# A change to a kernel

A Trainium2 kernel in Tile for eight cores. Each change is traced through the code before it is run; then its result is given, and at the end why.

## The inputs

From the reference program:

~~~python
kernel_name = 'mk_flamingo_gated_d1_seqx_r4_44239e'
~~~

The reference program's inputs, by name, type and shape, before any split over the cores:

~~~text
x: bfloat16 [16, 128, 256]
ctx_1024: bfloat16 [16, 128, 256]
g_xattn: bfloat16 [1]
g_ffn: bfloat16 [1]
L0_ffn_router_w: bfloat16 [256, 8]
L0_ffn_w1: bfloat16 [8, 256, 1024]
L0_ffn_b1: bfloat16 [8, 1024]
L0_ffn_w2: bfloat16 [8, 1024, 256]
L0_ffn_b2: bfloat16 [8, 256]
~~~

## The kernel

This version passes the check below.

~~~python
import numpy as np
import ml_dtypes
import concourse.bass as bass
import concourse.tile as tile
from concourse import libnrt, mybir
BF = mybir.dt.bfloat16
F32 = mybir.dt.float32
U32 = mybir.dt.uint32
I32 = mybir.dt.int32
ACTF = mybir.ActivationFunctionType
ALU = mybir.AluOpType
P = 128
D = 256
S = 128
NB = 2
E = 8
H = 1024
HC = 8
C = 64
BIG = 256.0
EPS = 1e-5
CORES = ("core_a", "core_b", "hbm")
def input_shard_spec():
    return {"x": (CORES, None, None), "ctx_1024": (CORES, None, None)}
def _tables():
    heads, hd = 16, 16
    half = hd // 2
    gam = 1.0 - np.exp(np.linspace(np.log(1.0 / 32.0), np.log(1.0 / 512.0), heads))
    base = (np.arange(0, hd, 2, dtype=np.float64) + 0.4 * hd) / (1.4 * hd)
    pos = np.arange(S, dtype=np.float64)
    scale = base[None, :] ** (pos / 512.0)[:, None]
    inv = 1.0 / 10000.0 ** (np.arange(half, dtype=np.float64) / half)
    ang = pos[:, None] * inv[None, :]
    sgn = np.tile(np.array([-1.0, 1.0]), half)
    dec = gam[None, :] ** (pos - 64.0)[:, None]
    out = []
    for down in (True, False):
        sc = 1.0 / scale if down else scale
        dc = 1.0 / dec if down else dec
        cos = np.repeat(np.cos(ang) * sc, 2, axis=-1)
        sin = np.repeat(np.sin(ang) * sc, 2, axis=-1) * sgn[None, :]
        out.append((dc[:, :, None] * cos[:, None, :]).reshape(S, D))
        out.append((dc[:, :, None] * sin[:, None, :]).reshape(S, D))
    return out
def _bf(a):
    return np.ascontiguousarray(a.astype(np.float32)).astype(ml_dtypes.bfloat16)
def _pack(cols):
    off, pos, parts = {}, 0, []
    for k, v in cols.items():
        off[k] = (pos, v.shape[1])
        parts.append(v)
        pos += v.shape[1]
        if pos % 2:
            parts.append(np.zeros((P, 1)))
            pos += 1
    return np.concatenate(parts, axis=1), off
def _consts():
    p = np.arange(P)
    ml = p % 64
    a = {}
    a["ident"] = np.eye(P)
    ev = ((p // 16) % 2 == 0).astype(np.float64)[:, None]
    a["even"] = np.concatenate([ev, 1.0 - ev], axis=1)
    a["causal"] = (ml[:, None] <= np.arange(64)[None, :]).astype(np.float64)
    a["bdiag"] = (p[:, None] // 16 == p[None, :] // 16).astype(np.float64)
    b = {}
    b["tri"] = (p[:, None] < p[None, :]).astype(np.float64) - BIG * np.eye(P)
    b["iota8"] = np.tile(np.arange(E, dtype=np.float64)[None, :], (P, 1))
    return _pack(a), _pack(b)
def kernel(tc, ins, outs):
    nc = tc.nc
    (ca, offa), (cb, offb) = _consts()
    tabs = _tables()
    tk_dram = nc.inline_tensor(_bf(np.concatenate(tabs[0:2], axis=1)), name="rope_k")
    ca = np.concatenate([ca] + tabs[2:4], axis=1)
    ca_dram = nc.inline_tensor(_bf(ca), name="const_a")
    cb_dram = nc.inline_tensor(_bf(cb), name="const_b")
    with tc.sbuf_pool(name="sb", bufs=1) as sb:
        fin = [sb.tile([P, D], BF, name=f"fin{b}") for b in range(NB)]
        every = [sb.tile([P, 8, D], BF, name=f"every{b}") for b in range(NB)]
        rx = [sb.tile([P, 8, 2 * C], BF, name=f"rx{b}") for b in range(NB)]
        yr = [sb.tile([P, 2, 8, C], BF, name=f"yr{b}") for b in range(NB)]
        crx = sb.tile([1, 8, NB], I32, name="crx")
        shared = [t[:] for t in (*every, *rx, *yr, crx)]
        with tc.collective(replica_groups=[list(range(8))], shared_outs=shared, sems=9) as cc:
            with tc.manual_schedule():
                _compute(tc, cc, sb, ins, fin, rx, yr, crx, offa, offb, ca, cb, tk_dram, ca_dram, cb_dram)
            _gather(tc, cc, outs[0], fin, every)
def _gather(tc, cc, out, fin, every):
    nc = tc.nc
    sems = cc.sems[5:9]
    ov = out.rearrange("(r b) s d -> b s r d", r=8)
    for arm in tc.SwitchCoreId([mybir.EngineType.Pool, mybir.EngineType.SP], n=256):
        me = arm.logical % 8
        phys = [libnrt.logical_to_physical_core_id(arm.logical - me + r, arm.node_id_4, trn_type="TRN2") for r in range(8)]
        assert phys[me] == arm.pa.phys
        mask = [libnrt.get_dma_mask_from_physical(p, phys[0]) for p in phys]
        full = max(bin(m).count("1") for m in mask)
        far = [int(bin(m).count("1") < full) for m in mask]
        if me == 0:
            for b in range(NB):
                nc.sync.dma_start(out=ov[b, :, 0, :], in_=fin[b][:])
            for b in range(NB):
                for f in (1, 0):
                    rs_ = [r for r in range(1, 8) if far[r] == f]
                    lo, hi = rs_[0], rs_[-1] + 1
                    assert rs_ == list(range(lo, hi))
                    cc.wait_inc(sems[2 * f + b], sum(bin(mask[r]).count("1") for r in rs_), acquire=[every[b][:, lo:hi, :]])
                    nc.sync.dma_start(out=ov[b, :, lo:hi, :], in_=every[b][:, lo:hi, :])
        else:
            pa = libnrt.PhysicalAddress.from_phys(phys[0], node_id=arm.node_id_4)
            for b in range(NB):
                cc.remote_dma(every[b][:, me, :], fin[b][:], remote_sem=sems[2 * far[me] + b], pid=pa.pnc, routing_id=pa.rid,
                              dma_engine_mask=mask[me])
def _compute(tc, cc, sb, ins, fin, rx, yr, crx, offa, offb, ca, cb, tk_dram, ca_dram, cb_dram):
    nc = tc.nc
    x, ctx = ins["x"], ins["ctx_1024"]
    xs = sb.tile([P, NB, D], BF, name="xs")
    nc.sync.dma_start(out=xs[:], in_=x.rearrange("b s d -> s b d"))
    tk = sb.tile([P, 2, D], BF, name="tk")
    nc.scalar.dma_start(out=tk[:], in_=tk_dram[:].rearrange("p (a d) -> p a d", a=2))
    gx = sb.tile([P, 2], BF, name="gx")
    cx = sb.tile([P, NB, D], BF, name="cx")
    nc.sync.dma_start(out=cx[:], in_=ctx.rearrange("b s d -> s b d"))
    nc.scalar.dma_start(out=gx[:, 0:1], in_=ins["g_xattn"].rearrange("(o n) -> o n", o=1).to_broadcast([P, 1]))
    cat = sb.tile([P, ca.shape[1]], BF, name="cat")
    tq = cat[:, ca.shape[1] - 2 * D:].rearrange("p (a d) -> p a d", a=2)
    nc.sync.dma_start(out=cat[:], in_=ca_dram[:])
    wr = sb.tile([P, 2, E], BF, name="wr")
    b1r = sb.tile([P, P], BF, name="b1r")
    cbt = sb.tile([P, cb.shape[1]], BF, name="cbt")
    nc.vector.memset(b1r[64:128, :], 0.0)
    nc.gpsimd.dma_start(out=wr[:], in_=ins["L0_ffn_router_w"].rearrange("(c p) e -> p c e", p=P))
    nc.gpsimd.dma_start(out=cbt[:], in_=cb_dram[:])
    nc.scalar.dma_start(out=gx[:, 1:2], in_=ins["g_ffn"].rearrange("(o n) -> o n", o=1).to_broadcast([P, 1]))
    nc.gpsimd.dma_start(out=b1r[0:64, :], in_=ins["L0_ffn_b1"].rearrange("e (c p) -> (e c) p", p=P))
    nc.gpsimd.dma_start(out=b1r[64:80, :], in_=ins["L0_ffn_b2"].rearrange("e (c p) -> (e c) p", p=P))
    mine_p = nc.gpsimd.partition_id()
    mine = nc.sync.partition_id()
    w1 = sb.tile([P, 2, H], BF, name="w1")
    w2 = sb.tile([P, HC, D], BF, name="w2")
    nc.sync.dma_start(out=w1[:], in_=ins["L0_ffn_w1"][bass.ds(mine, 1)].rearrange("o (c p) h -> p (o c) h", p=P))
    nc.sync.dma_start(out=w2[:], in_=ins["L0_ffn_w2"][bass.ds(mine, 1)].rearrange("o (c p) d -> p (o c) d", p=P))
    def cv(k):
        if k in offa:
            o, n = offa[k]
            return cat[:, o:o + n]
        o, n = offb[k]
        return cbt[:, o:o + n]
    nc.scalar.preload_act_table(ACTF.Gelu)
    ones = sb.tile([P, P], BF, name="ones")
    iotac = sb.tile([P, C], BF, name="iotac")
    dum = sb.tile([P, P], BF, name="dum")
    nc.vector.memset(dum[:], 0.0)
    mhalf = sb.tile([P, NB], F32, name="mhalf")
    nc.vector.memset(mhalf[:], -0.5)
    nc.vector.memset(ones[:], 1.0)
    hT = [sb.tile([P, HC, 8, C], BF, name=f"hT{b}") for b in range(NB)]
    yT = [sb.tile([P, 8, 2, C], BF, name=f"yT{b}") for b in range(NB)]
    def spin(bank, n, w=512):
        for _ in range(n):
            nc.tensor.matmul(bank[:, 0:w], lhsT=dum[:], rhs=dum[:, 0:1].to_broadcast([P, w]), start=True, stop=True, skip_group_check=True)
    tg = sb.tile([P, 2], F32, name="tg")
    nc.scalar.activation(tg[:, 0:1], gx[:, 0:1], ACTF.Tanh)
    bst = sb.tile([P, NB, 6], F32, name="bst")
    mv = sb.tile([P, NB, 2], F32, name="mv")
    rs = sb.tile([P, NB], F32, name="rs")
    ve = sb.tile([P, NB], F32, name="ve")
    rsg = sb.tile([P, NB], F32, name="rsg")
    for b in range(NB):
        nc.vector.bn_stats(bst[:, b, :], xs[:, b, :])
    for b in range(NB):
        nc.vector.bn_aggr(mv[:, b, :], bst[:, b, :])
    nc.vector.tensor_scalar(ve[:], mv[:, :, 1], EPS, None, ALU.add)
    nc.gpsimd.tensor_tensor(rs[:], ve[:], mhalf[:], ALU.pow)
    nc.gpsimd.tensor_tensor(rsg[:], rs[:], tg[:, 0:1].to_broadcast([P, NB]), ALU.mult)
    ev = sb.tile([P, 2], F32, name="ev")
    nc.gpsimd.tensor_copy(ev[:], cv("even"))
    nc.gpsimd.iota(iotac[:], pattern=[[1, C]], base=-int(BIG), channel_multiplier=0, allow_small_or_imprecise_dtypes=True)
    def pairs(ap):
        return ap.rearrange("p (i two) -> p i two", two=2)
    def rope(pr, src, tab, b):
        nc.vector.tensor_tensor(pr[b][:, 0, :], src, tab[:, 0, :], ALU.mult)
        nc.vector.tensor_tensor(pairs(pr[b][:, 1, :]), pairs(src)[:, :, ::-1], pairs(tab[:, 1, :]), ALU.mult)
    kp = [sb.tile([P, 2, D], BF, name=f"kp{b}") for b in range(NB)]
    qp = [sb.tile([P, 2, D], BF, name=f"qp{b}") for b in range(NB)]
    xc = [sb.tile([P, D], BF, name=f"xc{b}") for b in range(NB)]
    for b in range(NB):
        rope(kp, cx[:, b, :], tk, b)
    for b in range(NB):
        nc.vector.tensor_scalar(xc[b][:], xs[:, b, :], mv[:, b, 0:1], rsg[:, b:b + 1], ALU.subtract, ALU.mult)
    for b in range(NB):
        rope(qp, xc[b][:], tq, b)
    kT = sb.tile([P, 4, P], BF, name="kT")
    qT = [sb.tile([P, 2, 2, P], BF, name=f"qT{b}") for b in range(NB)]
    sm = [[sb.tile([P, 4, 64], BF, name=f"sm{b}{r}") for r in range(4)] for b in range(NB)]
    stt = sb.tile([P, 4, P], BF, name="stt")
    x1 = [sb.tile([P, D], BF, name=f"x1_{b}") for b in range(NB)]
    bst2 = sb.tile([P, NB, 6], F32, name="bst2")
    mv2 = sb.tile([P, NB, 2], F32, name="mv2")
    rs2 = sb.tile([P, NB], F32, name="rs2")
    ve2 = sb.tile([P, NB], F32, name="ve2")
    whl = sb.tile([P, 2, 2, E], BF, name="whl")
    with tc.psum_pool(name="psa", bufs=1) as psa:
        def bank(k, w=512):
            return psa.tile([P, w], F32, name=k, tag="s", bufs=4)
        o = [psa.tile([P, D], F32, name=f"o{b}", tag=f"o{b}") for b in range(NB)]
        def tp(k, shape, nm, dt=F32):
            return psa.tile(shape, dt, name=nm, tag=f"tp{k}")
        def turn(dst, pr, c):
            cs = slice(c * P, (c + 1) * P)
            nc.tensor.matmul(dst, lhsT=pr[:, 0, cs], rhs=cv("ident"), start=True, stop=False)
            nc.tensor.matmul(dst, lhsT=pr[:, 1, cs], rhs=cv("ident"), start=False, stop=True)
        spin(bank("wet"), 8)
        tpk = psa.tile([P, 4, P], F32, name="tpk", tag="s", bufs=4)
        for b in range(NB):
            for c in range(2):
                turn(tpk[:, 2 * b + c, :], kp[b], c)
        nc.scalar.copy(kT[:], tpk[:])
        st = psa.tile([P, 4, P], F32, name="st", tag="s", bufs=4)
        for b in range(NB):
            for c in range(2):
                cs = slice(c * P, (c + 1) * P)
                nc.tensor.matmul(st[:, 2 * b + c, :], lhsT=kp[b][0:64, 0, cs], rhs=cx[0:64, b, cs], start=True, stop=False)
                nc.tensor.matmul(st[:, 2 * b + c, :], lhsT=kp[b][0:64, 1, cs], rhs=cx[0:64, b, cs], start=False, stop=True)
        nc.vector.tensor_tensor(stt[:], st[:], cv("bdiag").unsqueeze(1).to_broadcast([P, 4, P]), ALU.mult)
        tpq = [tp(b, [P, 2, P], f"tpq{b}") for b in range(NB)]
        for b in range(NB):
            for c in range(2):
                turn(tpq[b][:, c, :], qp[b], c)
        for b in range(NB):
            nc.tensor.matmul(o[b][:], lhsT=cv("ident"), rhs=xs[:, b, :], start=True, stop=False, skip_group_check=True)
        wm = psa.tile([P, E], F32, name="wm", tag="s", bufs=4)
        for c in range(2):
            nc.tensor.matmul(wm[:], lhsT=ones, rhs=wr[:, c, :], start=(c == 0), stop=(c == 1))
        for par in range(2):
            nc.scalar.activation(qT[0][:, :, par, :], tpq[0][:], ACTF.Copy, scale=ev[:, par:par + 1])
        nc.vector.tensor_scalar(qT[1][:, :, 1, :], tpq[1][:], ev[:, 1:2], None, ALU.mult)
        nc.scalar.activation(qT[1][:, :, 0, :], tpq[1][:], ACTF.Copy, scale=ev[:, 0:1])
        for t in range(2):
            nc.gpsimd.memset(yT[t][:], 0.0)
        b1T = sb.tile([P, P], F32, name="b1T")
        wmm = sb.tile([P, E], F32, name="wmm")
        wcf = sb.tile([P, 2, E], F32, name="wcf")
        nc.scalar.activation(wmm[:], wm[:], ACTF.Copy, scale=1.0 / D)
        nc.scalar.activation(tg[:, 1:2], gx[:, 1:2], ACTF.Tanh)
        spin(bank("wet"), 4)
        sps = [[None] * 4 for _ in range(NB)]
        def score(b, r):
            if b == 1 and r < 2:
                sps[b][r] = tp(r, [P, 4, 64], f"sps{b}{r}")
            else:
                sps[b][r] = psa.tile([P, 4, 64], F32, name=f"sps{b}{r}", tag="s", bufs=4)
            for c in range(2):
                for blk in range(2):
                    nc.tensor.matmul(
                        sps[b][r][64 * blk:64 * blk + 64, 2 * c:2 * c + 2, :],
                        lhsT=kT[32 * r:32 * r + 32, 2 * b + c, 64 * blk:64 * blk + 64],
                        rhs=qT[b][32 * r:32 * r + 32, c, :, 64 * blk:64 * blk + 64],
                        start=True, stop=True)
        def past(b):
            for c in range(2):
                for par in range(2):
                    nc.tensor.matmul(o[b][64:128, c * P:(c + 1) * P], lhsT=qT[b][:, c, par, 64:128], rhs=stt[:, 2 * b + c, :],
                                     start=False, stop=False, skip_group_check=True)
        for r in range(4):
            score(0, r)
        for r in range(2):
            score(1, r)
        past(0)
        past(1)
        for r in range(2, 4):
            score(1, r)
        cau = cv("causal").unsqueeze(1).to_broadcast([P, 4, 64])
        for b, r in ((0, 1), (0, 2), (1, 0), (1, 1), (1, 2)):
            nc.scalar.copy(sm[b][r][:], sps[b][r][:])
        for b, r in ((0, 0), (0, 3)):
            nc.vector.tensor_tensor(sm[b][r][:], sps[b][r][:], cau, ALU.mult)
        nc.gpsimd.tensor_tensor(sm[0][1][:], sm[0][1][:], cau, ALU.mult)
        nc.vector.tensor_tensor(sm[0][2][:], sm[0][2][:], cau, ALU.mult)
        nc.vector.tensor_tensor(sm[1][0][:], sm[1][0][:], cau, ALU.mult)
        nc.vector.tensor_tensor(sm[1][3][:], sps[1][3][:], cau, ALU.mult)
        nc.gpsimd.tensor_tensor(sm[1][1][:, 0:2, :], sm[1][1][:, 0:2, :], cau[:, 0:2, :], ALU.mult)
        nc.vector.tensor_tensor(sm[1][2][:], sm[1][2][:], cau, ALU.mult)
        nc.vector.tensor_tensor(sm[1][1][:, 2:4, :], sm[1][1][:, 2:4, :], cau[:, 2:4, :], ALU.mult)
        def attend(b, rows):
            for r in rows:
                for c in range(2):
                    for par in range(2):
                        h = c * 8 + r * 2 + par
                        for blk in range(2):
                            nc.tensor.matmul(
                                o[b][64 * blk:64 * blk + 64, h * 16:h * 16 + 16],
                                lhsT=sm[b][r][64 * blk:64 * blk + 64, 2 * c + par, :],
                                rhs=cx[64 * blk:64 * blk + 64, b, h * 16:h * 16 + 16],
                                start=False, stop=True, skip_group_check=True)
        nc.gpsimd.tensor_tensor(wcf[:], wr[:], wmm[:].unsqueeze(1).to_broadcast([P, 2, E]), ALU.subtract)
        nc.gpsimd.tensor_copy(whl[:, 0, :, :], wcf[:])
        nc.gpsimd.tensor_tensor(whl[:, 1, :, :], wcf[:], whl[:, 0, :, :], ALU.subtract)
        attend(0, (0, 3, 2, 1))
        xtp, x1T = [None] * NB, [None] * NB
        nc.scalar.copy(x1[0][:], o[0][:])
        attend(1, (0, 3))
        nc.vector.bn_stats(bst2[:, 0, :], x1[0][:])
        def turn_x1(b):
            xtp[b] = tp(b, [P, 2, P], f"xtp{b}", BF)
            x1T[b] = sb.tile([P, 2, P], BF, name=f"x1T{b}")
            for c in range(2):
                nc.tensor.transpose(xtp[b][:, c, :], x1[b][:, c * P:(c + 1) * P], cv("ident"))
            nc.scalar.copy(x1T[b][:], xtp[b][:])
        attend(1, (2, 1))
        nc.scalar.copy(x1[1][:], o[1][:])
        spin(bank("wet"), 1)
        turn_x1(0)
        spin(bank("wet"), 1, 384)
        nc.vector.bn_aggr(mv2[:, 0, :], bst2[:, 0, :])
        nc.vector.bn_stats(bst2[:, 1, :], x1[1][:])
        turn_x1(1)
        b1p = psa.tile([P, P], BF, name="b1p", tag="s", bufs=4)
        nc.tensor.transpose(b1p[:], b1r[:], cv("ident"))
        nc.scalar.copy(b1T[:], b1p[:])
        bown = sb.tile([P, HC + 2], F32, name="bown")
        nc.gpsimd.tensor_copy(bown[:, 0:HC], b1T[:, bass.ds(mine_p * HC, HC)])
        nc.gpsimd.tensor_copy(bown[:, HC:HC + 2], b1T[:, bass.ds(mine_p * 2 + E * HC, 2)])
        spin(bank("wet"), 1)
        nc.vector.bn_aggr(mv2[:, 1, :], bst2[:, 1, :])
        nc.vector.tensor_scalar(ve2[:], mv2[:, :, 1], EPS, None, ALU.add)
        ngm = sb.tile([P, 1], F32, name="ngm")
        nc.gpsimd.tensor_scalar(ngm[:], mv2[:, 1, 0:1], -1.0, None, ALU.mult)
        nc.gpsimd.tensor_tensor(rs2[:], ve2[:], mhalf[:], ALU.pow)
        xn = [sb.tile([P, D], BF, name=f"xn{b}") for b in range(NB)]
        lg = [tp(0, [P, E], "lg0"), psa.tile([P, E], F32, name="lg1", tag="s", bufs=4)]
        for b in range(NB):
            k = 0
            for c in range(2):
                for hl in range(2):
                    nc.tensor.matmul(lg[b][:], lhsT=x1T[b][:, c, :], rhs=whl[:, hl, c, :], start=(k == 0), stop=(k == 3))
                    k += 1
        ops = [psa.tile([P, D], F32, name=f"ops{b}", tag=f"o{b}") for b in range(NB)]
        for b in range(NB):
            nc.tensor.matmul(ops[b][:], lhsT=cv("ident"), rhs=x1[b][:], start=True, stop=False, skip_group_check=True)
        spin(bank("wet"), 2)
        m8 = sb.tile([P, NB, 8], F32, name="m8")
        i8 = sb.tile([P, NB, 8], U32, name="i8")
        def top(b):
            nc.vector.max(m8[:, b, :], lg[b][:])
            nc.vector.max_index(i8[:, b, :], m8[:, b, :], lg[b][:])
        s12 = sb.tile([P, NB, 2, E], BF, name="s12")
        rk = [tp(1, [P, E], "rk0"), psa.tile([P, E], F32, name="rk1", tag="s", bufs=4)]
        for b in range(NB):
            top(b)
            nc.vector.tensor_tensor(s12[:, b], cv("iota8").unsqueeze(1).to_broadcast([P, 2, E]),
                                    i8[:, b, 0:2].unsqueeze(2).to_broadcast([P, 2, E]), ALU.is_equal)
            for k in range(2):
                nc.tensor.matmul(rk[b][:], lhsT=cv("tri"), rhs=s12[:, b, k, :], start=(k == 0), stop=(k == 1))
        ct = psa.tile([1, NB, E], F32, name="ct", tag="s", bufs=4)
        for k in range(2):
            nc.tensor.matmul(ct[:], lhsT=ones[:, 0:1], rhs=s12[:, :, k, :], start=(k == 0), stop=(k == 1))
        spin(bank("wet"), 2)
        nmr = sb.tile([P, 1], F32, name="nmr")
        nc.gpsimd.tensor_tensor(nmr[:], ngm[:], rs2[:, 1:2], ALU.mult)
        nc.vector.tensor_scalar(xn[0][:], x1[0][:], mv2[:, 0, 0:1], rs2[:, 0:1], ALU.subtract, ALU.mult)
        nc.scalar.activation(xn[1][:], x1[1][:], ACTF.Identity, bias=nmr[:], scale=rs2[:, 1:2])
        pes, xds = [None] * NB, [None] * NB
        ctx_ = sb.tile([1, 8, NB], I32, name="ctx_")
        cni = sb.tile([1, 1], I32, name="cni")
        cnr = sb.tile([1, NB], I32, name="cnr")
        def disp(b):
            pes[b] = sb.tile([P, E, C], BF, name=f"pes{b}")
            nc.vector.tensor_tensor(pes[b][:], iotac.unsqueeze(1).to_broadcast([P, E, C]),
                                    rk[b].unsqueeze(2).to_broadcast([P, E, C]), ALU.is_equal)
            xds[b] = sb.tile([P, E, 2 * C], BF, name=f"xds{b}")
            for c in range(2):
                xd = psa.tile([P, E, C], F32, name="xd", tag="s", bufs=4)
                nc.tensor.matmul(xd[:], lhsT=xn[b][:, c * P:(c + 1) * P], rhs=pes[b][:], start=True, stop=True)
                dst = xds[b][:, :, c * C:(c + 1) * C]
                if c == 0:
                    nc.scalar.activation(dst, xd[:], ACTF.Copy)
                else:
                    nc.vector.tensor_copy(dst, xd[:])
        def a2a(dst, src, k):
            return cc.remote_dma_broadcast_einops(dst, src, remote_sem=cc.sems[k], rearrange="R p S f -> S p R f")
        nc.vector.tensor_scalar(ctx_[:].rearrange("o e b -> o b e"), ct[:], 1.0, float(C), ALU.max, ALU.min)
        nc.vector.reduce_max(cni[:], ct[:].rearrange("o b e -> o (b e)"), axis=mybir.AxisListType.X)
        incs = [None] * 5
        incs[4] = a2a(crx[:], ctx_[:], 4)
        disp(0)
        incs[0] = a2a(rx[0][:], xds[0][:], 0)
        disp(1)
        incs[1] = a2a(rx[1][:], xds[1][:], 1)
        dl = sb.tile([P, NB], F32, name="dl")
        nc.gpsimd.tensor_tensor(dl[:], m8[:, :, 0], m8[:, :, 1], ALU.subtract)
        nc.gpsimd.tensor_tensor(dl[:], dl[:], rs2[:], ALU.mult)
        th = sb.tile([P, NB], F32, name="th")
        nc.scalar.activation(th[:], dl[:], ACTF.Tanh, scale=0.5)
        wt = sb.tile([P, NB, 2], F32, name="wt")
        nc.gpsimd.tensor_scalar(wt[:, :, 0], th[:], 0.5, 0.5, ALU.mult, ALU.add)
        nc.gpsimd.tensor_scalar(wt[:, :, 1], th[:], -0.5, 0.5, ALU.mult, ALU.add)
        nc.gpsimd.tensor_scalar(wt[:], wt[:], tg[:, 1:2], None, ALU.mult)
        d12 = sb.tile([P, NB, 2, E], F32, name="d12")
        nc.gpsimd.tensor_tensor(d12[:], s12[:], wt[:].unsqueeze(3).to_broadcast([P, NB, 2, E]), ALU.mult)
        gt = sb.tile([P, NB, E], BF, name="gt")
        nc.gpsimd.tensor_tensor(gt[:], d12[:, :, 0, :], d12[:, :, 1, :], ALU.add)
        pesg, pts = [None] * NB, [None] * NB
        for b in range(NB):
            pesg[b] = sb.tile([P, E, C], BF, name=f"pesg{b}")
            nc.gpsimd.tensor_tensor(pesg[b][:], pes[b][:], gt[:, b, :].unsqueeze(2).to_broadcast([P, E, C]), ALU.mult)
        cc.wait_inc(cc.sems[4], incs[4], acquire=[crx[:]])
        nc.vector.reduce_max(cnr[:], crx[:].rearrange("o r b -> o b r"), axis=mybir.AxisListType.X)
        most = nc.alloc_registers("most", engines=[mybir.EngineType.PE, mybir.EngineType.Activation, mybir.EngineType.DVE, mybir.EngineType.SP])
        s64, s128 = {}, {}
        for eng in (nc.tensor, nc.scalar, nc.vector):
            k = {v: eng.alloc_register(f"k{v}") for v in (1, 8, C, 2 * C)}
            for v, r in k.items():
                eng.reg_mov(r, v)
            n = [eng.alloc_register(f"n{b}") for b in range(NB)]
            eng.load(n, cnr[0:1, :])
            one = (k[1], k[1])
            for b in range(NB):
                sr = [eng.shape_register(2 * b + i) for i in range(2)]
                eng.move_shape(sr, [[(k[1], n[b]), (k[w], k[8]), one, one] for w in (C, 2 * C)])
                s64[eng, b], s128[eng, b] = sr
        for eng in (nc.tensor, nc.scalar, nc.vector, nc.sync):
            eng.load([r for r in most if r.engine == eng.engine], cni[0:1, :])
        over = nc.snap(most, donate=True, min_val=0, max_val=NB * P)
        def turn_sel(b):
            ptp = psa.tile([P, 4, P], BF, name="ptp", tag="s", bufs=4)
            for q in range(4):
                nc.tensor.transpose(ptp[:, q, :], pesg[b][:, 2 * q:2 * q + 2, :].rearrange("p e c -> p (e c)"), cv("ident"))
            pts[b] = sb.tile([P, 4, P], BF, name=f"pts{b}")
            nc.vector.tensor_copy(pts[b][:], ptp[:])
        yp = [None] * 2
        def mm1(b, hc):
            hp = psa.tile([P, 8, C], F32, name="hp", tag="s", bufs=4)
            for c in range(2):
                nc.tensor.matmul(hp[:].shape_from_register(s64[nc.tensor, b]), lhsT=w1[:, c, hc * P:(hc + 1) * P],
                                 rhs=rx[b][:, :, c * C:(c + 1) * C].shape_from_register(s128[nc.tensor, b]), start=(c == 0), stop=(c == 1))
            sh = s64[nc.scalar, b]
            nc.scalar.activation(hT[b][:, hc].shape_from_register(sh), hp[:].shape_from_register(sh), ACTF.Gelu, bias=bown[:, hc:hc + 1])
        def mm2(b, hc):
            sh = s64[nc.tensor, b]
            for c in range(2):
                if hc == 0:
                    yp[c] = tp(c, [P, 8, C], f"yp{c}")
                nc.tensor.matmul(yp[c][:].shape_from_register(sh), lhsT=w2[:, hc, c * P:(c + 1) * P], rhs=hT[b][:, hc].shape_from_register(sh),
                                 start=(hc == 0), stop=(hc == HC - 1))
            if hc == HC - 1:
                for c in range(2):
                    nc.vector.tensor_scalar(yT[b][:, :, c, :].shape_from_register(s128[nc.vector, b]), yp[c][:].shape_from_register(s64[nc.vector, b]),
                                            bown[:, HC + c:HC + c + 1], None, ALU.add)
                incs[2 + b] = cc.remote_dma_broadcast_einops(yr[b][:], yT[b][:], remote_sem=cc.sems[2 + b], rearrange="R p S c s -> S p c R s")
        def comb(b):
            cc.wait_inc(cc.sems[2 + b], incs[2 + b], acquire=[yr[b][:]])
            ytp = psa.tile([P, 4, D], BF, name="ytp", tag="s", bufs=4)
            yss = sb.tile([P, 4, D], BF, name=f"yss{b}")
            yv = yr[b][:].rearrange("p c (q two) s -> p q c (two s)", two=2)
            for q in range(4):
                for c in range(2):
                    nc.tensor.transpose(ytp[:, q, c * P:(c + 1) * P], yv[:, q, c], cv("ident"))
                if q == 1:
                    nc.scalar.copy(yss[:, 0:2, :], ytp[:, 0:2, :])
            nc.vector.tensor_copy(yss[:, 2:4, :], ytp[:, 2:4, :])
            for q in range(4):
                nc.tensor.matmul(ops[b][:], lhsT=pts[b][:, q, :], rhs=yss[:, q, :], start=False, stop=(q == 3), skip_group_check=True)
            if b == 0:
                nc.scalar.copy(fin[0][:], ops[0][:])
            else:
                nc.vector.tensor_copy(fin[1][:], ops[1][:])
        def dense():
            def ring(shape, nm, dt=F32):
                return psa.tile(shape, dt, name=nm, tag="s", bufs=4)
            b2 = sb.tile([E, D], BF, name="b2")
            nc.scalar.dma_start(out=b2[:], in_=ins["L0_ffn_b2"][:, :])
            gtp = ring([E, NB * P], "gtp", BF)
            for b in range(NB):
                nc.tensor.transpose(gtp[:, b * P:(b + 1) * P], gt[:, b, :], cv("ident"))
            gT = sb.tile([E, NB * P], BF, name="gT")
            nc.scalar.copy(gT[:], gtp[:])
            for b in range(NB):
                nc.tensor.matmul(ops[b][:], lhsT=cv("ident"), rhs=x1[b][:], start=True, stop=False, skip_group_check=True)
                nc.tensor.matmul(ops[b][:], lhsT=gT[:, b * P:(b + 1) * P], rhs=b2[:], start=False, stop=False, skip_group_check=True)
            xnT = sb.tile([P, 2, NB * P], BF, name="xnT")
            tx = ring([P, 2, NB * P], "tx", BF)
            for c in range(2):
                for b in range(NB):
                    nc.tensor.transpose(tx[:, c, b * P:(b + 1) * P], xn[b][:, c * P:(c + 1) * P], cv("ident"))
            nc.scalar.copy(xnT[:], tx[:])
            gf = sb.tile([P, NB, E], F32, name="gf")
            nc.vector.tensor_copy(gf[:], gt[:])
            hd = sb.tile([P, HC, NB * P], BF, name="hd")
            for e in range(E):
                u1 = sb.tile([P, 2, H], BF, name="u1", bufs=2)
                u2 = sb.tile([P, HC, D], BF, name="u2", bufs=2)
                nc.scalar.dma_start(out=u1[:], in_=ins["L0_ffn_w1"][e].rearrange("(c p) h -> p c h", p=P))
                nc.scalar.dma_start(out=u2[:], in_=ins["L0_ffn_w2"][e].rearrange("(c p) d -> p c d", p=P))
                for hc in range(HC):
                    hq = ring([P, NB * P], "hq")
                    for c in range(2):
                        nc.tensor.matmul(hq[:], lhsT=u1[:, c, hc * P:(hc + 1) * P], rhs=xnT[:, c, :], start=(c == 0), stop=(c == 1))
                    nc.scalar.activation(hd[:, hc, :], hq[:], ACTF.Gelu, bias=b1T[:, e * HC + hc:e * HC + hc + 1])
                for b in range(NB):
                    yq = ring([P, D], "yq")
                    for hc in range(HC):
                        nc.tensor.matmul(yq[:], lhsT=hd[:, hc, b * P:(b + 1) * P], rhs=u2[:, hc, :], start=(hc == 0), stop=(hc == HC - 1))
                    yd = sb.tile([P, D], BF, name="yd", bufs=2)
                    nc.vector.tensor_scalar(yd[:], yq[:], gf[:, b, e:e + 1], None, ALU.mult)
                    nc.tensor.matmul(ops[b][:], lhsT=cv("ident"), rhs=yd[:], start=False, stop=(e == E - 1), skip_group_check=True)
            nc.scalar.copy(fin[0][:], ops[0][:])
            nc.vector.tensor_copy(fin[1][:], ops[1][:])
        turn_sel(0)
        turn_sel(1)
        steps = [(b, hc) for b in range(NB) for hc in range(HC)]
        lag = 2
        for i in range(len(steps) + lag):
            if i < len(steps):
                if steps[i][1] == 0:
                    b = steps[i][0]
                    cc.wait_inc(cc.sems[b], incs[b], acquire=[rx[b][:]])
                mm1(*steps[i])
            if i >= lag:
                mm2(*steps[i - lag])
            if i == 14:
                comb(0)
        comb(1)
        with tc.If(over > C):
            dense()
~~~

## The check

Each version is built for the chip and then run in the instruction-level simulator with its race detector on. The run must end, and the outputs must be finite and agree with the reference within bounds. A version can fail by a data race, a semaphore race, a deadlock, NaN or inf, wrong values, a read of memory that it has not written, or a refusal by the build. The simulator fills memory that was never written with NaN and refuses most reads of bytes that still belong to an earlier tile. Tile gives a tile its slot at its first write; tiles of one tag take their slots in the order in which the code first writes them, while other ready work may be reordered; a deadlock over slots is found when the kernel is built.

## Change 1, to the kernel above

~~~diff
--- before.py
+++ after.py
@@ -79,16 +79,16 @@
         fin = [sb.tile([P, D], BF, name=f"fin{b}") for b in range(NB)]
         every = [sb.tile([P, 8, D], BF, name=f"every{b}") for b in range(NB)]
         rx = [sb.tile([P, 8, 2 * C], BF, name=f"rx{b}") for b in range(NB)]
-        yr = [sb.tile([P, 2, 8, C], BF, name=f"yr{b}") for b in range(NB)]
-        crx = sb.tile([1, 8, NB], I32, name="crx")
-        shared = [t[:] for t in (*every, *rx, *yr, crx)]
-        with tc.collective(replica_groups=[list(range(8))], shared_outs=shared, sems=9) as cc:
+        yr = [[sb.tile([P, 8, C], BF, name=f"yr{b}{c}") for c in range(2)] for b in range(NB)]
+        crx = sb.tile([1, 8, NB], F32, name="crx")
+        shared = [t[:] for t in (*every, *rx, *yr[0], *yr[1], crx)]
+        with tc.collective(replica_groups=[list(range(8))], shared_outs=shared, sems=11) as cc:
             with tc.manual_schedule():
                 _compute(tc, cc, sb, ins, fin, rx, yr, crx, offa, offb, ca, cb, tk_dram, ca_dram, cb_dram)
             _gather(tc, cc, outs[0], fin, every)
 def _gather(tc, cc, out, fin, every):
     nc = tc.nc
-    sems = cc.sems[5:9]
+    sems = cc.sems[7:11]
     ov = out.rearrange("(r b) s d -> b s r d", r=8)
     for arm in tc.SwitchCoreId([mybir.EngineType.Pool, mybir.EngineType.SP], n=256):
         me = arm.logical % 8
@@ -156,7 +156,7 @@
     nc.vector.memset(mhalf[:], -0.5)
     nc.vector.memset(ones[:], 1.0)
     hT = [sb.tile([P, HC, 8, C], BF, name=f"hT{b}") for b in range(NB)]
-    yT = [sb.tile([P, 8, 2, C], BF, name=f"yT{b}") for b in range(NB)]
+    yT = [[sb.tile([P, 8, C], BF, name=f"yT{b}{c}") for c in range(2)] for b in range(NB)]
     def spin(bank, n, w=512):
         for _ in range(n):
             nc.tensor.matmul(bank[:, 0:w], lhsT=dum[:], rhs=dum[:, 0:1].to_broadcast([P, w]), start=True, stop=True, skip_group_check=True)
@@ -237,8 +237,9 @@
             nc.scalar.activation(qT[0][:, :, par, :], tpq[0][:], ACTF.Copy, scale=ev[:, par:par + 1])
         nc.vector.tensor_scalar(qT[1][:, :, 1, :], tpq[1][:], ev[:, 1:2], None, ALU.mult)
         nc.scalar.activation(qT[1][:, :, 0, :], tpq[1][:], ACTF.Copy, scale=ev[:, 0:1])
-        for t in range(2):
-            nc.gpsimd.memset(yT[t][:], 0.0)
+        for b in range(NB):
+            for c in range(2):
+                nc.gpsimd.memset(yT[b][c][:], 0.0)
         b1T = sb.tile([P, P], F32, name="b1T")
         wmm = sb.tile([P, E], F32, name="wmm")
         wcf = sb.tile([P, 2, E], F32, name="wcf")
@@ -319,14 +320,10 @@
         b1p = psa.tile([P, P], BF, name="b1p", tag="s", bufs=4)
         nc.tensor.transpose(b1p[:], b1r[:], cv("ident"))
         nc.scalar.copy(b1T[:], b1p[:])
-        bown = sb.tile([P, HC + 2], F32, name="bown")
-        nc.gpsimd.tensor_copy(bown[:, 0:HC], b1T[:, bass.ds(mine_p * HC, HC)])
-        nc.gpsimd.tensor_copy(bown[:, HC:HC + 2], b1T[:, bass.ds(mine_p * 2 + E * HC, 2)])
         spin(bank("wet"), 1)
         nc.vector.bn_aggr(mv2[:, 1, :], bst2[:, 1, :])
         nc.vector.tensor_scalar(ve2[:], mv2[:, :, 1], EPS, None, ALU.add)
-        ngm = sb.tile([P, 1], F32, name="ngm")
-        nc.gpsimd.tensor_scalar(ngm[:], mv2[:, 1, 0:1], -1.0, None, ALU.mult)
+        ngm = sb.tile([P, NB], F32, name="ngm")
         nc.gpsimd.tensor_tensor(rs2[:], ve2[:], mhalf[:], ALU.pow)
         xn = [sb.tile([P, D], BF, name=f"xn{b}") for b in range(NB)]
         lg = [tp(0, [P, E], "lg0"), psa.tile([P, E], F32, name="lg1", tag="s", bufs=4)]
@@ -339,7 +336,6 @@
         ops = [psa.tile([P, D], F32, name=f"ops{b}", tag=f"o{b}") for b in range(NB)]
         for b in range(NB):
             nc.tensor.matmul(ops[b][:], lhsT=cv("ident"), rhs=x1[b][:], start=True, stop=False, skip_group_check=True)
-        spin(bank("wet"), 2)
         m8 = sb.tile([P, NB, 8], F32, name="m8")
         i8 = sb.tile([P, NB, 8], U32, name="i8")
         def top(b):
@@ -347,6 +343,9 @@
             nc.vector.max_index(i8[:, b, :], m8[:, b, :], lg[b][:])
         s12 = sb.tile([P, NB, 2, E], BF, name="s12")
         rk = [tp(1, [P, E], "rk0"), psa.tile([P, E], F32, name="rk1", tag="s", bufs=4)]
+        nmr = sb.tile([P, NB], F32, name="nmr")
+        nc.gpsimd.tensor_tensor(ngm[:], mv2[:, :, 0], rs2[:], ALU.mult)
+        nc.gpsimd.tensor_scalar(nmr[:], ngm[:], -1.0, None, ALU.mult)
         for b in range(NB):
             top(b)
             nc.vector.tensor_tensor(s12[:, b], cv("iota8").unsqueeze(1).to_broadcast([P, 2, E]),
@@ -356,38 +355,50 @@
         ct = psa.tile([1, NB, E], F32, name="ct", tag="s", bufs=4)
         for k in range(2):
             nc.tensor.matmul(ct[:], lhsT=ones[:, 0:1], rhs=s12[:, :, k, :], start=(k == 0), stop=(k == 1))
-        spin(bank("wet"), 2)
-        nmr = sb.tile([P, 1], F32, name="nmr")
-        nc.gpsimd.tensor_tensor(nmr[:], ngm[:], rs2[:, 1:2], ALU.mult)
-        nc.vector.tensor_scalar(xn[0][:], x1[0][:], mv2[:, 0, 0:1], rs2[:, 0:1], ALU.subtract, ALU.mult)
-        nc.scalar.activation(xn[1][:], x1[1][:], ACTF.Identity, bias=nmr[:], scale=rs2[:, 1:2])
-        pes, xds = [None] * NB, [None] * NB
-        ctx_ = sb.tile([1, 8, NB], I32, name="ctx_")
+        pes = [sb.tile([P, E, C], BF, name=f"pes{b}") for b in range(NB)]
+        xds = [sb.tile([P, E, 2 * C], BF, name=f"xds{b}") for b in range(NB)]
+        csend = sb.tile([1, 8, NB], F32, name="csend")
         cni = sb.tile([1, 1], I32, name="cni")
-        cnr = sb.tile([1, NB], I32, name="cnr")
-        def disp(b):
-            pes[b] = sb.tile([P, E, C], BF, name=f"pes{b}")
-            nc.vector.tensor_tensor(pes[b][:], iotac.unsqueeze(1).to_broadcast([P, E, C]),
-                                    rk[b].unsqueeze(2).to_broadcast([P, E, C]), ALU.is_equal)
-            xds[b] = sb.tile([P, E, 2 * C], BF, name=f"xds{b}")
-            for c in range(2):
-                xd = psa.tile([P, E, C], F32, name="xd", tag="s", bufs=4)
-                nc.tensor.matmul(xd[:], lhsT=xn[b][:, c * P:(c + 1) * P], rhs=pes[b][:], start=True, stop=True)
-                dst = xds[b][:, :, c * C:(c + 1) * C]
-                if c == 0:
-                    nc.scalar.activation(dst, xd[:], ACTF.Copy)
-                else:
-                    nc.vector.tensor_copy(dst, xd[:])
+        cnf = sb.tile([1, 5, NB], F32, name="cnf")
+        cnr = sb.tile([1, 5, NB], I32, name="cnr")
+        def normal(b):
+            nc.scalar.activation(xn[b][:], x1[b][:], ACTF.Identity, bias=nmr[:, b:b + 1], scale=rs2[:, b:b + 1])
+        def sel(eng, b, src, h):
+            es = slice(4 * h, 4 * h + 4)
+            eng.tensor_tensor(pes[b][:, es, :], iotac.unsqueeze(1).to_broadcast([P, 4, C]), src[:, es].unsqueeze(2).to_broadcast([P, 4, C]), ALU.is_equal)
+        def disp(b, h):
+            es = slice(4 * h, 4 * h + 4)
+            xd = psa.tile([P, 2, 4, C], F32, name="xd", tag="s", bufs=4)
+            for c in range(2):
+                nc.tensor.matmul(xd[:, c], lhsT=xn[b][:, c * P:(c + 1) * P], rhs=pes[b][:, es, :], start=True, stop=True)
+            nc.scalar.activation(xds[b][:, es, 0:C], xd[:, 0], ACTF.Copy)
+            if b == 0 and h == 0:
+                nc.scalar.activation(xds[b][:, es, C:2 * C], xd[:, 1], ACTF.Copy)
+            else:
+                nc.vector.tensor_copy(xds[b][:, es, C:2 * C], xd[:, 1])
         def a2a(dst, src, k):
             return cc.remote_dma_broadcast_einops(dst, src, remote_sem=cc.sems[k], rearrange="R p S f -> S p R f")
-        nc.vector.tensor_scalar(ctx_[:].rearrange("o e b -> o b e"), ct[:], 1.0, float(C), ALU.max, ALU.min)
-        nc.vector.reduce_max(cni[:], ct[:].rearrange("o b e -> o (b e)"), axis=mybir.AxisListType.X)
-        incs = [None] * 5
-        incs[4] = a2a(crx[:], ctx_[:], 4)
-        disp(0)
+        normal(0)
+        nc.scalar.activation(csend[:].rearrange("o e b -> o b e"), ct[:], ACTF.Copy)
+        normal(1)
+        sel(nc.vector, 0, rk[0], 0)
+        sel(nc.vector, 0, rk[0], 1)
+        incs = [None] * 7
+        sel(nc.vector, 1, rk[1], 0)
+        incs[2] = a2a(crx[:], csend[:], 2)
+        spin(bank("wet"), 1)
+        for h in range(2):
+            disp(0, h)
+        sel(nc.vector, 1, rk[1], 1)
         incs[0] = a2a(rx[0][:], xds[0][:], 0)
-        disp(1)
+        for h in range(2):
+            disp(1, h)
         incs[1] = a2a(rx[1][:], xds[1][:], 1)
+        spin(bank("wet"), 5)
+        bown = sb.tile([P, HC + 2], F32, name="bown")
+        nc.gpsimd.tensor_copy(bown[:, 0:HC], b1T[:, bass.ds(mine_p * HC, HC)])
+        nc.gpsimd.tensor_copy(bown[:, HC:HC + 2], b1T[:, bass.ds(mine_p * 2 + E * HC, 2)])
+        nc.vector.reduce_max(cni[:], csend[:].rearrange("o e b -> o (e b)"), axis=mybir.AxisListType.X)
         dl = sb.tile([P, NB], F32, name="dl")
         nc.gpsimd.tensor_tensor(dl[:], m8[:, :, 0], m8[:, :, 1], ALU.subtract)
         nc.gpsimd.tensor_tensor(dl[:], dl[:], rs2[:], ALU.mult)
@@ -401,71 +412,77 @@
         nc.gpsimd.tensor_tensor(d12[:], s12[:], wt[:].unsqueeze(3).to_broadcast([P, NB, 2, E]), ALU.mult)
         gt = sb.tile([P, NB, E], BF, name="gt")
         nc.gpsimd.tensor_tensor(gt[:], d12[:, :, 0, :], d12[:, :, 1, :], ALU.add)
-        pesg, pts = [None] * NB, [None] * NB
-        for b in range(NB):
-            pesg[b] = sb.tile([P, E, C], BF, name=f"pesg{b}")
-            nc.gpsimd.tensor_tensor(pesg[b][:], pes[b][:], gt[:, b, :].unsqueeze(2).to_broadcast([P, E, C]), ALU.mult)
-        cc.wait_inc(cc.sems[4], incs[4], acquire=[crx[:]])
-        nc.vector.reduce_max(cnr[:], crx[:].rearrange("o r b -> o b r"), axis=mybir.AxisListType.X)
+        cc.wait_inc(cc.sems[2], incs[2], acquire=[crx[:]])
+        nc.vector.tensor_reduce(cnf[:, 0:4, :], crx[:].rearrange("o (q two) b -> o q b two", two=2), axis=mybir.AxisListType.X, op=ALU.max)
+        nc.vector.tensor_reduce(cnf[:, 4, :], cnf[:, 0:4, :].rearrange("o q b -> o b q"), axis=mybir.AxisListType.X, op=ALU.max)
+        nc.vector.tensor_scalar(cnr[:], cnf[:], 1.0, float(C), ALU.max, ALU.min)
+        pe, act, dve = nc.tensor, nc.scalar, nc.vector
         most = nc.alloc_registers("most", engines=[mybir.EngineType.PE, mybir.EngineType.Activation, mybir.EngineType.DVE, mybir.EngineType.SP])
-        s64, s128 = {}, {}
-        for eng in (nc.tensor, nc.scalar, nc.vector):
-            k = {v: eng.alloc_register(f"k{v}") for v in (1, 8, C, 2 * C)}
+        shp = {}
+        def shapes(eng, qs):
+            k = {v: eng.alloc_register(f"k{v}") for v in (1, 2, 8, C, 2 * C)}
             for v, r in k.items():
                 eng.reg_mov(r, v)
-            n = [eng.alloc_register(f"n{b}") for b in range(NB)]
-            eng.load(n, cnr[0:1, :])
+            n = [eng.alloc_register(f"n{i}") for i in range(len(qs) * NB)]
+            eng.load(n, cnr[0:1, qs[0]:qs[-1] + 1, :].rearrange("o q b -> o (q b)"))
             one = (k[1], k[1])
-            for b in range(NB):
-                sr = [eng.shape_register(2 * b + i) for i in range(2)]
-                eng.move_shape(sr, [[(k[1], n[b]), (k[w], k[8]), one, one] for w in (C, 2 * C)])
-                s64[eng, b], s128[eng, b] = sr
-        for eng in (nc.tensor, nc.scalar, nc.vector, nc.sync):
+            for i, q in enumerate(qs):
+                for b in range(NB):
+                    strides = (C, 2 * C) if eng is pe else (C,)
+                    sr = [eng.shape_register(2 * (2 * i + b) + t) for t in range(len(strides))]
+                    eng.move_shape(sr, [[(k[1], n[2 * i + b]), (k[t], k[2 if q < 4 else 8]), one, one] for t in strides])
+                    shp[eng, b, q] = sr
+        shapes(pe, range(5))
+        shapes(act, [4])
+        shapes(dve, [4])
+        for eng in (pe, act, dve, nc.sync):
             eng.load([r for r in most if r.engine == eng.engine], cni[0:1, :])
         over = nc.snap(most, donate=True, min_val=0, max_val=NB * P)
+        pesg = [sb.tile([P, E, C], BF, name=f"pesg{b}") for b in range(NB)]
+        pts = [sb.tile([P, 4, P], BF, name=f"pts{b}") for b in range(NB)]
         def turn_sel(b):
+            nc.vector.tensor_tensor(pesg[b][:], pes[b][:], gt[:, b, :].unsqueeze(2).to_broadcast([P, E, C]), ALU.mult)
             ptp = psa.tile([P, 4, P], BF, name="ptp", tag="s", bufs=4)
             for q in range(4):
                 nc.tensor.transpose(ptp[:, q, :], pesg[b][:, 2 * q:2 * q + 2, :].rearrange("p e c -> p (e c)"), cv("ident"))
-            pts[b] = sb.tile([P, 4, P], BF, name=f"pts{b}")
             nc.vector.tensor_copy(pts[b][:], ptp[:])
         yp = [None] * 2
+        def spans(hc):
+            return [(0, 8, 4)] if hc == 0 else [(2 * q, 2 * q + 2, q) for q in range(4)]
         def mm1(b, hc):
             hp = psa.tile([P, 8, C], F32, name="hp", tag="s", bufs=4)
-            for c in range(2):
-                nc.tensor.matmul(hp[:].shape_from_register(s64[nc.tensor, b]), lhsT=w1[:, c, hc * P:(hc + 1) * P],
-                                 rhs=rx[b][:, :, c * C:(c + 1) * C].shape_from_register(s128[nc.tensor, b]), start=(c == 0), stop=(c == 1))
-            sh = s64[nc.scalar, b]
+            for lo, hi, q in spans(hc):
+                for c in range(2):
+                    s64, s128 = shp[pe, b, q]
+                    nc.tensor.matmul(hp[:, lo:hi].shape_from_register(s64), lhsT=w1[:, c, hc * P:(hc + 1) * P],
+                                     rhs=rx[b][:, lo:hi, c * C:(c + 1) * C].shape_from_register(s128), start=(c == 0), stop=(c == 1))
+            sh = shp[act, b, 4][0]
             nc.scalar.activation(hT[b][:, hc].shape_from_register(sh), hp[:].shape_from_register(sh), ACTF.Gelu, bias=bown[:, hc:hc + 1])
-        def mm2(b, hc):
-            sh = s64[nc.tensor, b]
-            for c in range(2):
-                if hc == 0:
-                    yp[c] = tp(c, [P, 8, C], f"yp{c}")
-                nc.tensor.matmul(yp[c][:].shape_from_register(sh), lhsT=w2[:, hc, c * P:(c + 1) * P], rhs=hT[b][:, hc].shape_from_register(sh),
-                                 start=(hc == 0), stop=(hc == HC - 1))
+        def mm2(b, c, hc):
+            if hc == 0:
+                yp[c] = tp(c, [P, 8, C], f"yp{c}")
+            for lo, hi, q in spans(hc):
+                sh = shp[pe, b, q][0]
+                nc.tensor.matmul(yp[c][:, lo:hi].shape_from_register(sh), lhsT=w2[:, hc, c * P:(c + 1) * P],
+                                 rhs=hT[b][:, hc, lo:hi].shape_from_register(sh), start=(hc == 0), stop=(hc == HC - 1), skip_group_check=True)
             if hc == HC - 1:
-                for c in range(2):
-                    nc.vector.tensor_scalar(yT[b][:, :, c, :].shape_from_register(s128[nc.vector, b]), yp[c][:].shape_from_register(s64[nc.vector, b]),
-                                            bown[:, HC + c:HC + c + 1], None, ALU.add)
-                incs[2 + b] = cc.remote_dma_broadcast_einops(yr[b][:], yT[b][:], remote_sem=cc.sems[2 + b], rearrange="R p S c s -> S p c R s")
-        def comb(b):
-            cc.wait_inc(cc.sems[2 + b], incs[2 + b], acquire=[yr[b][:]])
-            ytp = psa.tile([P, 4, D], BF, name="ytp", tag="s", bufs=4)
-            yss = sb.tile([P, 4, D], BF, name=f"yss{b}")
-            yv = yr[b][:].rearrange("p c (q two) s -> p q c (two s)", two=2)
+                sh = shp[dve, b, 4][0]
+                nc.vector.tensor_scalar(yT[b][c][:].shape_from_register(sh), yp[c][:].shape_from_register(sh), bown[:, HC + c:HC + c + 1], None, ALU.add)
+                k = 3 + 2 * b + c
+                incs[k] = a2a(yr[b][c][:], yT[b][c][:], k)
+        def comb(b, c):
+            k = 3 + 2 * b + c
+            cc.wait_inc(cc.sems[k], incs[k], acquire=[yr[b][c][:]])
+            ytp = psa.tile([P, 4, P], BF, name="ytp", tag="s", bufs=4)
+            yss = sb.tile([P, 4, P], BF, name=f"yss{b}{c}")
             for q in range(4):
-                for c in range(2):
-                    nc.tensor.transpose(ytp[:, q, c * P:(c + 1) * P], yv[:, q, c], cv("ident"))
-                if q == 1:
-                    nc.scalar.copy(yss[:, 0:2, :], ytp[:, 0:2, :])
+                nc.tensor.transpose(ytp[:, q, :], yr[b][c][:, 2 * q:2 * q + 2, :].rearrange("p e s -> p (e s)"), cv("ident"))
+            nc.scalar.copy(yss[:, 0:2, :], ytp[:, 0:2, :])
             nc.vector.tensor_copy(yss[:, 2:4, :], ytp[:, 2:4, :])
+            cs = slice(c * P, (c + 1) * P)
             for q in range(4):
-                nc.tensor.matmul(ops[b][:], lhsT=pts[b][:, q, :], rhs=yss[:, q, :], start=False, stop=(q == 3), skip_group_check=True)
-            if b == 0:
-                nc.scalar.copy(fin[0][:], ops[0][:])
-            else:
-                nc.vector.tensor_copy(fin[1][:], ops[1][:])
+                nc.tensor.matmul(ops[b][:, cs], lhsT=pts[b][:, q, :], rhs=yss[:, q, :], start=False, stop=(q == 3), skip_group_check=True)
+            nc.vector.tensor_copy(fin[b][:, cs], ops[b][:, cs])
         def dense():
             def ring(shape, nm, dt=F32):
                 return psa.tile(shape, dt, name=nm, tag="s", bufs=4)
@@ -507,20 +524,23 @@
                     nc.tensor.matmul(ops[b][:], lhsT=cv("ident"), rhs=yd[:], start=False, stop=(e == E - 1), skip_group_check=True)
             nc.scalar.copy(fin[0][:], ops[0][:])
             nc.vector.tensor_copy(fin[1][:], ops[1][:])
-        turn_sel(0)
-        turn_sel(1)
-        steps = [(b, hc) for b in range(NB) for hc in range(HC)]
         lag = 2
-        for i in range(len(steps) + lag):
-            if i < len(steps):
-                if steps[i][1] == 0:
-                    b = steps[i][0]
-                    cc.wait_inc(cc.sems[b], incs[b], acquire=[rx[b][:]])
-                mm1(*steps[i])
-            if i >= lag:
-                mm2(*steps[i - lag])
-            if i == 14:
-                comb(0)
-        comb(1)
+        for b in range(NB):
+            cc.wait_inc(cc.sems[b], incs[b], acquire=[rx[b][:]])
+            for i in range(HC + lag):
+                if i < HC:
+                    mm1(b, i)
+                if i >= lag:
+                    mm2(b, 0, i - lag)
+                    if b == 0:
+                        mm2(b, 1, i - lag)
+                if b == 0 and i in (5, 7):
+                    turn_sel((i - 5) // 2)
+                if b == 1 and i in (7, 8):
+                    comb(0, i - 7)
+        for hc in range(HC):
+            mm2(1, 1, hc)
+        comb(1, 0)
+        comb(1, 1)
         with tc.If(over > C):
             dense()
~~~

### Trace

1. Diff in order.
- `yr`, `yT`: split per chunk into [P,8,C] tiles; `crx` becomes F32; `sems=11`, the gather takes 7..10.
- `memset` of `yT`: four tiles.
- `bown` moves after the dispatch; `ngm`/`nmr` become [P,NB]; two spins leave.
- Dispatch: `sel` per four experts, `xd` [P,2,4,C] on tag "s", `csend` F32, crx semaphore 2, `xn` on ScalarE.
- Counts: `cnf`/`cnr` [1,5,NB]; PE shape registers for five values of q, ScalarE and VectorE for q=4 only.
- `mm1`/`mm2`: `spans(hc)`, tags "s", tp0, tp1; one send per (b,c) on semaphores 3..6.
- `comb` per chunk; new loop order.

2. Semaphores. rx uses 0 and 1, crx uses 2, `k = 3 + 2 * b + c` gives 3,4,5,6, and `cc.sems[7:11]` serves the gather. Eleven, with no index shared. Each `incs[k]` is set before its wait: `incs[3]` and `incs[4]` are set at b=0, i=9, and `comb(0, 0)` comes at b=1, i=7. `incs[5]` is set at b=1, i=9 and `incs[6]` after the loop, both before `comb(1, .)`. Closed.

3. Counts. `ct` is [1,NB,E] in PSUM; ScalarE reads it and writes F32 to SBUF through `"o e b -> o b e"`, legal. `crx` then holds [source, b]. The first `tensor_reduce` takes max over `two`, giving `cnf[q,b]` for sources 2q and 2q+1; the second gives row 4, the max over all. `tensor_scalar` clamps to 1..64 into I32. `cni` reads the unclamped `csend`, so the overflow test keeps its meaning. Each byte is written before it is read.

4. Slots of tag "s" around dispatch. Order of first writes: lg1, rk1, ct, wet, xd(0,0), xd(0,1). Is rk1's slot needed before `sel(nc.vector, 1, rk[1], 1)`, which stands behind the VectorE copy of xd(0,1)? A strict ring of four would put xd(0,1) on rk1 and close a cycle. The old code had lg1, wet, rk1, ct, wet, xd c0, xd c1, and there too the sixth and seventh tiles reach rk1's place: c1 would take it while `disp(1)` reads rk1 behind c1's VectorE copy. That version builds, so slots come from those freed. lg1, ct and wet have their last readers or writers coded before xd(0,1), so a free slot exists. No cycle here.

5. `xd` is 2x4x64 fp32 = 2048 bytes, one bank. The second `start=True` clears bits, not data (the Trainium skill's PSUM page), and c=0 is already complete in one matmul. All of `xds` is written before its send: expert halves 0..3 and 4..7, columns 0..63 and 64..127.

6. `nmr` = -(mean*rs2), and `Identity` gives x*rs2 - mean*rs2, the same normalisation. `bown` is written on GpSimd from SBUF `b1T` before its first use in `mm1`. `yT` is fully zeroed, so sending all 64 columns after a partial write is defined. `pesg` is read only after `turn_sel` writes it. Shape register indices reach 2*(2*4+1)+1 = 19 on PE; the printed lines give no limit to hold that against.

7. `mm2`. First trip hc=0: `spans(0)` is [(0,8,4)], so `yp[c]` is written on 8 x n4 columns with start=True. Trips 1..7 add on n_q columns per pair with start=False, where the bits are set. Columns n_q..n4 keep the hc=0 partial sum: finite, written. VectorE reads 8 x n4 of `yp`, exactly what hc=0 wrote. Those extra slots hold no token, so `pts` has zeros there. Every hT read at hc>0 is limited to n_q. Closed for `yp`.

8. `mm1`. Does `hp` get the same cover? It is a new tile at every call: `hp = psa.tile([P, 8, C], F32, name="hp", tag="s", bufs=4)`. At hc=0 the write is 8 x n4. At hc=1 the writes are `hp[:, 2q:2q+2].shape_from_register(s64)` with n_q, for q=0..3. The reader is `sh = shp[act, b, 4][0]` with `hp[:].shape_from_register(sh)`, so ScalarE reads n4 columns for all eight sources.

9. Numbers: 128 tokens with two experts each over eight experts average 32 per source and expert. If pair maxima are 38, 33, 41, 36, then n4 = 41. For q=1, sources 2 and 3 are written in columns 0..32 and read in 0..40: eight fp32 columns per source that this hp never wrote. Middle trip hc=4 and last trip hc=7 repeat it, for both b.

10. Could an earlier write cover them? hc=0's wide write went to another hp tile. Even when a slot returns after some trips, its old bytes belong to the earlier hp, and before that to xd, wet or ptp. Only equality of all four pair maxima would close the gap, and n4 being their maximum makes that unlikely for eight sources' counts. The values do not reach the output, because `mm2` at hc>0 reads only n_q columns of hT; the numbers would come out right. The read itself is still of bytes left by another tile, which the check refuses.

11. Remaining places: `mm1`'s four start/stop pairs share a bank but run one after another, each closed before the next, so no sum is lost. `comb` writes disjoint column halves of `ops` and of `fin[b]`, and `fin` is complete. `dense` restarts `ops` with start=True.

12. Forecast: synchronisation, semaphores and arithmetic hold as far as traced. The one fault found is the ScalarE Gelu reading n4 columns of an `hp` filled only to n_q from hc=1 on, met on every schedule once the pair maxima differ. It should appear as a refused stale read. The remaining doubt is whether such a harmless value is caught at byte level.

Verdict before the run: it reads memory that it has not written, or goes out of bounds (chance of passing: 24 in 100).

### Result

The version read memory that it had not written, or went out of bounds.

~~~text
concourse.bass_interp.WorkerFailure: Worker process crashed during simulation: 1 (exit code 1), 2 (exit code 1), 3 (exit code 1), 4 (exit code 1), 5 (exit code 1), 6 (exit code 1), 7 (exit code 1), 8 (exit code 1)
Worker 1 raised RuntimeError: Attempt to read data for psum tensor hp_580 (id: 38) accessed memory that's potentially conflicting with
- xd_496 (line 371, id: 34)
(The other workers' errors are in this exception's `raised`, and on stderr.)
~~~

## Trying a fix

Steps 8 to 10 found this: `hp_580` is the partly filled `hp` of `mm1`, and `xd_496` the earlier tile of tag "s" whose bytes ScalarE's n4-wide Gelu reaches. The repair must write all n4 columns of each `hp`; the c=0 matmul can, leaving c=1 narrow.

~~~diff
--- before.py
+++ after.py
@@ -452,9 +452,9 @@
         def mm1(b, hc):
             hp = psa.tile([P, 8, C], F32, name="hp", tag="s", bufs=4)
-            for lo, hi, q in spans(hc):
-                for c in range(2):
+            for c in range(2):
+                for lo, hi, q in spans(hc * c):
                     s64, s128 = shp[pe, b, q]
                     nc.tensor.matmul(hp[:, lo:hi].shape_from_register(s64), lhsT=w1[:, c, hc * P:(hc + 1) * P],
-                                     rhs=rx[b][:, lo:hi, c * C:(c + 1) * C].shape_from_register(s128), start=(c == 0), stop=(c == 1))
+                                     rhs=rx[b][:, lo:hi, c * C:(c + 1) * C].shape_from_register(s128), start=(c == 0), stop=(c == 1), skip_group_check=True)
             sh = shp[act, b, 4][0]
             nc.scalar.activation(hT[b][:, hc].shape_from_register(sh), hp[:].shape_from_register(sh), ACTF.Gelu, bias=bown[:, hc:hc + 1])
~~~

Each `hp` now gets one wide start over 8 x n4 columns, the extent Gelu reads; c=1 then adds on n_q columns whose bits are set. `mm2` still ignores the remaining columns at hc>0. The group mixes a wide start with narrow stops, as `yp` already does, hence the same `skip_group_check=True`. Slots and semaphores are unchanged. The remaining risk is a later fault in the combine or gather that this crash hid. Chance of passing: 84 in 100.

The patched version passed the check.

The run confirms that the wide first matmul covers what Gelu reads; the patched version was not run on a chip. The patch cures the fault and adds no order. It gives up the narrowing of the c=0 matmuls in `mm1` at hc>0. The try's "must write all n4 columns" is too strong: a Gelu per pair with n_q would also do, given ScalarE shapes for each pair. Whether `skip_group_check=True` was needed was not tested alone.

## Why change 1 failed

For most reads, this Gelu's of `hp` included, every byte read from a tile must have been written under that tile; the check's rule on unwritten memory and earlier tiles' bytes gives it. Before the change, one count `n[b]` fed both the PE shapes of `hp`'s matmuls and the ScalarE shape of its Gelu, so the extent written and the extent read were equal at each hc.

On a chip the extra columns would be finite leftovers put through Gelu into hT columns that `mm2` reads at hc>0 only up to n_q; by the code the output is unaffected, so only the checker objects.

The trace in hindsight. The forecast was right, and steps 8 to 10 decided it. Step 4 miscounts in passing: in a strict ring of four over its old order, only the seventh tile (xd c1) falls on rk1's place, and the sixth falls on the first wet's; its argument needs only c1. Step 9's maxima 38, 33, 41, 36 are an illustration, not printed values; its eight columns per source (41 − 33) follow from them. The refusal settles step 12's doubt whether a harmless read is caught, and bears out step 10's list of earlier holders, which includes xd. Step 4's slot argument leaned on the old code building; that this version reached simulation settles that no slot cycle stood in it. Step 6 left the limit on shape register indices open; the build accepted them. The patched version's pass bears out the trace's finding that synchronisation and arithmetic hold elsewhere, as far as the check sees them.

To carry over. When matmul widths are narrowed per group under runtime counts, compare for each PSUM tile the columns written to that tile before its reader runs with those the reader takes. A wide first write covers only the tile it went to.
